# A change to a kernel

A Trainium2 kernel in raw Bass. Each change is traced through the code before it is run; then its result is given, and at the end why.

## The inputs

From the reference program:

~~~python
kernel_name = 'mk_xattn_seq_d1_seqx_r2_34e14f'
~~~

The reference program's inputs, by name, type and shape:

~~~text
x: float32 [8, 512, 1024]
ctx_2048: float32 [8, 512, 1024]
mask_BxS2_bf1: bool [8, 512]
L0_xattn_Wq: float32 [1024, 1024]
L0_xattn_Wk: float32 [1024, 1024]
L0_xattn_Wv: float32 [1024, 1024]
L0_xattn_Wo: float32 [1024, 1024]
L0_xattn_ln_gamma: float32 [1024]
L0_xattn_ln_beta: float32 [1024]
L0_xattn_gate: float32 [1]
~~~

## The kernel

This version passes the check below. Parts that the changes do not touch are left out, as marked.

~~~python
from contextlib import ExitStack
import numpy as np
import concourse.bass as bass
from concourse import mybir
F32 = mybir.dt.float32
F32R = mybir.dt.float32r
U8 = mybir.dt.uint8
ACT = mybir.ActivationFunctionType
ALU = mybir.AluOpType
P = 128
B, T, D = 8, 512, 1024
HD = 64
KT = D // P
PAIRS = D // P
TB = T // P
UNITS = 2 * TB
BY_V = KT // 2
SCALE = HD ** -0.5
EPS = 1e-5
BIG = 3.0e38
MASKED = -1.0e30
WQ, WK, WV, WO = range(4)
LAST = B * PAIRS - 1
FILL_S = (0, 4, 4, 4, 4, 4, 5, 5)
FILL_T = (4, 2, 2, 2, 2, 2, 2, 2)
FILL_GAP = (4, 12)
FILL_O = (1, 1, 1, 1, 1, 1, 2, 0)
assert sum(FILL_S) + sum(FILL_T) + sum(FILL_GAP) + sum(FILL_O) == 3 * 3 * KT
def xattn_kernel(nc, xT, ctx, mask, wts, gamma, beta, gate, yT):
    es = ExitStack()
    with es:
        def sb(name, shape, dt=F32):
            return es.enter_context(nc.sbuf_tensor(name, shape, dt))
        def bank(name):
            return es.enter_context(nc.psum_tensor(name, [P, T], F32))
        def sem(name):
            return es.enter_context(nc.semaphore(name))
# ... lines 38 to 40 left out
        a_hi, a_lo = sb("a_hi", [P, KT, T], F32R), sb("a_lo", [P, KT, T], F32R)
        w_raw = sb("w_raw", [P, 2, D])
        w_hi, w_lo = sb("w_hi", [P, 4, D], F32R), sb("w_lo", [P, 4, D], F32R)
        q_st = sb("q_st", [P, 2, T], F32R)
        k_st = sb("k_st", [P, 2, 2, T], F32R)
# ... lines 46 to 64 left out
        pv = [bank("pv0"), bank("pv1")]
        po = so + pv
        pj = [bank("pj0"), bank("pj1")]
        const_ld, x_ld, ctx_ld, mask_ld = sem("const_ld"), sem("x_ld"), sem("ctx_ld"), sem("mask_ld")
        x_first, ctx_first = ([sem(f"{n}_first{i}") for i in range(4)] for n in ("x", "ctx"))
        w_ld = [sem("w_ld0"), sem("w_ld1")]
        y_st, kx_done = sem("y_st"), sem("kx_done")
        so_read = sem("so_read")
        pl_done = sem("pl_done")
        rinv_done, ql_done, kl_done, vl_done = sem("rinv_done"), sem("ql_done"), sem("kl_done"), sem("vl_done")
        oadd_done, ol_done = sem("oadd_done"), sem("ol_done")
        mask_done = sem("mask_done")
        bn_done, stat_done = sem("bn_done"), sem("stat_done")
        xlv_done, alv_done = sem("xlv_done"), sem("alv_done")
        tg_done, exp_done, vt_done, vh_done = sem("tg_done"), sem("exp_done"), sem("vt_done"), sem("vh_done")
        qh_done, kh_done, ph_done = sem("qh_done"), sem("kh_done"), sem("ph_done")
        otmp_done, oh_done, whi_done = sem("otmp_done"), sem("oh_done"), sem("whi_done")
        xh_done, at_done, ah_done = sem("xh_done"), sem("at_done"), sem("ah_done")
        ident_done, nhalf_done, scale_done, wlo_done = (
            sem("ident_done"), sem("nhalf_done"), sem("scale_done"), sem("wlo_done"))
        factor_done = sem("factor_done")
        rstd_done, z_done, xlp_done, alp_done = sem("rstd_done"), sem("z_done"), sem("xlp_done"), sem("alp_done")
        s_done, vtr_done, t_done, pv_done, op_done = (
            sem("s_done"), sem("vtr_done"), sem("t_done"), sem("pv_done"), sem("op_done"))
        q_done, k_done, v_done, ct_done = sem("q_done"), sem("k_done"), sem("v_done"), sem("ct_done")
        def f32(ap):
            return ap.bitcast(F32)
        def at(i):
            return cx[:, :, i * P:(i + 1) * P]
        def blocks(ap):
            return ap.rearrange("p (s t) -> p s t", s=TB)
        lo_half, hi_half = slice(0, HD), slice(HD, P)
        def w_number(kind, k):
            return 4 * k + {WV: 5, WO: 6, WQ: 7, WK: 8}[kind]
        def w_slot(kind):
            return 1 if kind in (WV, WQ) else 0
        def w_loaded(kind, k):
            return 16 * (2 * k + {WV: 3, WQ: 4, WO: 4, WK: 5}[kind])
        block = es.enter_context(nc.Block())
        def run_loops(eng, body):
            with eng.Fori(0, B - 1) as b:
                with eng.Fori(0, PAIRS - 2) as j:
                    body(b * PAIRS + j, b, j, "plain")
                body(b * PAIRS + (PAIRS - 2), b, PAIRS - 2, "prepare")
                body(b * PAIRS + (PAIRS - 1), b, PAIRS - 1, "switch")
            with eng.Fori(0, PAIRS - 2) as j:
                body(j + (B - 1) * PAIRS, B - 1, j, "plain")
            body(LAST - 1, B - 1, PAIRS - 2, "plain")
            body(LAST, B - 1, PAIRS - 1, "last")
        @block.sync
        def _(sp):
            def load_w(kind, j, k):
                m, s = w_number(kind, k), w_slot(kind)
                sp.wait_ge(wlo_done, m - 1)
                sp.nop(nofuse=True)
                sp.dma_start(w_raw[:, s], wts[kind][bass.ds(j, 1)].rearrange("a p n -> p (a n)")).then_inc(w_ld[s], 16)
            def load_mask(b):
                sp.dma_start(mask_u8[:], mask[bass.ds(b, 1), :].to_broadcast((P, T))).then_inc(mask_ld, 16)
            sp.sem_inc(y_st, 16)
            sp.dma_start(w_raw[:, 0], wts[WQ][0]).then_inc(w_ld[0], 16)
            for s in range(TB):
                sp.dma_start(cx[:, s], ctx[0, s * P:(s + 1) * P]).then_inc(ctx_first[s], 16)
            sp.dma_start(gam[:], gamma).then_inc(const_ld, 16)
            sp.dma_start(bet[:], beta).then_inc(const_ld, 16)
            sp.dma_start(gate_in[:], gate.to_broadcast((P, 1))).then_inc(const_ld, 16)
            load_mask(0)
            for c in range(4):
                sp.dma_start(xy[:, 0, 2 * c:2 * c + 2].rearrange("p k t -> p (k t)"),
                             xT[0, :, c * 2 * T:(c + 1) * 2 * T]).then_inc(x_first[c], 16)
            sp.dma_start(w_raw[:, 1], wts[WK][0]).then_inc(w_ld[1], 16)
            for m, (kind, j) in enumerate([(WV, 0), (WQ, 1), (WK, 1)], 2):
                sp.wait_ge(wlo_done, m - 1)
                sp.dma_start(w_raw[:, m % 2], wts[kind][j]).then_inc(w_ld[m % 2], 16)
            def load_quarter(b, i):
                sp.wait_ge(y_st, b * 16 + 16)
                sp.wait_ge(alv_done, b * BY_V + BY_V)
                sp.wait_ge(alp_done, b * BY_V + BY_V)
                sp.nop(nofuse=True)
                sp.dma_start(xy[:, bass.ds((b + 1) % 2, 1), bass.ds(2 * i, 2)].rearrange("p a k t -> p (a k t)"),
                             xT[bass.ds(b + 1, 1), :, bass.ds(i * 2 * T, 2 * T)].rearrange("a p n -> p (a n)")
                             ).then_inc(x_ld, 16)
                sp.dma_start(cx[:, bass.ds(i, 1)].rearrange("p a d -> p (a d)"),
                             ctx[bass.ds(b + 1, 1), bass.ds(i * P, P)].rearrange("a p d -> p (a d)")
                             ).then_inc(ctx_ld, 16)
            def next_mask(b):
                sp.wait_ge(mask_done, b * 4 + 4)
                sp.nop(nofuse=True)
                load_mask(b + 1)
            def first_weights(j, k):
                load_w(WV, (j + 1) % PAIRS if isinstance(j, int) else j + 1, k)
                load_w(WO, j, k)
            def second_weights(j, k):
                load_w(WQ, (j + 2) % PAIRS if isinstance(j, int) else j + 2, k)
                load_w(WK, (j + 2) % PAIRS if isinstance(j, int) else j + 2, k)
                swap_k(k)
            def swap_k(k):
                sp.wait_ge(kl_done, k * 2 + 4)
                for h, (src, dst) in enumerate(((lo_half, hi_half), (hi_half, lo_half))):
                    for order in range(2):
                        sp.dma_start(f32(k_st[dst, h, order]), f32(k_st[src, h, 1 - order])).then_inc(kx_done, 16)
            def store_y(b):
                sp.wait_ge(so_read, (b + 1) * (16 * PAIRS) + 4)
                sp.nop(nofuse=True)
                sp.dma_start(yT[bass.ds(b, 1)].rearrange("a p n -> p (a n)"),
                             xy[:, bass.ds(b % 2, 1)].rearrange("p a k t -> p (a k t)")).then_inc(y_st, 16)
            def weights(j, k):
                first_weights(j, k)
                second_weights(j, k)
            def batch(b, first=False):
                k = b * PAIRS
                first_weights(0, k)
                if not first:
                    store_y(b - 1)
                second_weights(0, k)
                next_mask(b)
                with sp.Fori(1, 5) as j:
                    weights(j, j + k)
                    load_quarter(b, j - 1)
                for j in range(5, PAIRS):
                    weights(j, k + j)
            swap_k(-1)
            batch(0, first=True)
            with sp.Fori(1, B - 1) as b:
                batch(b)
            first_weights(0, LAST + 1 - PAIRS)
            store_y(B - 2)
            second_weights(0, LAST + 1 - PAIRS)
            with sp.Fori(1, PAIRS - 2) as j:
                weights(j, j + (B - 1) * PAIRS)
            weights(PAIRS - 2, LAST - 1)
            load_w(WO, PAIRS - 1, LAST)
            for n in range(KT):
                sp.wait_ge(so_read, B * (16 * PAIRS) + 4 - KT + n + 1)
                sp.dma_start(yT[B - 1, :, n * T:(n + 1) * T], xy[:, (B - 1) % 2, n]).then_inc(y_st, 16)
            sp.wait_ge(y_st, 16 * B + 16 * KT)
        @block.tensor
        def _(pe):
            def scores(k, u):
                h, t = divmod(u, TB)
                if u == 0:
                    pe.wait_ge(ql_done, k * 2 + 2)
                    pe.wait_ge(kx_done, k * 64 + 64)
                pe.wait_ge(so_read, k * 16 + (u + 1 if u < 2 else u + 3))
                for order in range(2):
                    mm = pe.matmul(so[u % 2][:], q_st[:, h, t * P:(t + 1) * P], k_st[:, h, order],
                                   start=order == 0, stop=order == 1)
                mm.then_inc(s_done, 1)
            def turn_v(k):
                pe.wait_ge(vt_done, k + 1)
                pe.wait_ge(ident_done, 2)
                for s in range(TB):
                    mm = pe.transpose(pj[0][:, s * P:(s + 1) * P], vt[:, s * P:(s + 1) * P], ident[:])
                mm.then_inc(vtr_done, 1)
            def turn_p(k, u, kind):
                h, s = divmod(u, TB)
                if s == 0:
                    pe.wait_ge(scale_done, k * UNITS + TB * (h + 1))
                pe.wait_ge(pl_done, k * UNITS + (u + 1))
                for t in range(TB):
                    mm = pe.transpose(pt[u % 2][:, t * P:(t + 1) * P], prob[:, h * TB + t, s * P:(s + 1) * P],
                                      ident[:])
                mm.then_inc(t_done, 1)
            def values(k, u):
                h, s = divmod(u, TB)
                if s == 0:
                    pe.wait_ge(vl_done, k + 1)
                pe.wait_ge(pl_done, k * UNITS + (u + 3))
                w = v_st[:, s, 2 * h:2 * h + 2].rearrange("p a d -> p (a d)")
                pe.matmul(pv[h][:], w, pt_hi[:, u % 2], start=s == 0, stop=False)
                pe.matmul(pv[h][:], w, pt_lo[:, u % 2], start=False, stop=s == TB - 1).then_inc(pv_done, 1)
            def partial_out(k, n, kind, stream):
                if n == 0:
                    pe.wait_ge(oh_done, k + 1)
                    pe.wait_ge(wlo_done, w_number(WO, k) + (0 if kind == "last" else 1))
                if n < 2:
                    pe.wait_ge(so_read, k * 16 + (UNITS + n + 3))
                if n >= 4:
                    pe.wait_ge(so_read, k * 16 + (UNITS + n + 1))
                cols = slice(n * P, (n + 1) * P)
                pe.matmul(po[n % 4][:], w_hi[:, WO, cols], o_hi[:], start=True, stop=False)
                pe.matmul(po[n % 4][:], w_lo[:, WO, cols], o_hi[:], start=False, stop=False)
                if n == 0:
                    take(stream, FILL_O[0])
                    pe.wait_ge(ol_done, k + 1)
                pe.matmul(po[n % 4][:], w_hi[:, WO, cols], o_lo[:], start=False, stop=True).then_inc(op_done, 1)
                if n:
                    take(stream, FILL_O[n])
            def projections(k, b, kind):
                first = isinstance(k, int) and k == -1
                for w, dst, done, s_hi, s_lo in ((WQ, pj[1], q_done, x_hi, x_lo), (WK, pj[0], k_done, a_hi, a_lo),
                                                 (WV, pj[1], v_done, a_hi, a_lo)):
                    if first:
                        pe.wait_ge(wlo_done, w + 1)
                        if w == WV:
                            pe.wait_ge(ql_done, 2)
                    elif w == WQ:
                        pe.wait_ge(wlo_done, k * 4 + 4)
                        pe.wait_ge(vt_done, k + 1)
                    elif w == WK:
                        pe.wait_ge(wlo_done, k * 4 + 5)
                        pe.wait_ge(vl_done, k + 1)
                    else:
                        pe.wait_ge(wlo_done, k * 4 + 6)
                        pe.wait_ge(ql_done, k * 2 + 4)
                    for i in range(KT):
                        if kind == "switch" and w != WV:
                            by_v, by_p = (xlv_done, xlp_done) if w == WQ else (alv_done, alp_done)
                            pe.wait_ge(by_v if i < BY_V else by_p, b * BY_V + (BY_V + i % BY_V + 1))
                        cols = slice(i * P, (i + 1) * P)
                        pe.matmul(dst[:], w_hi[:, w, cols], s_hi[:, i], start=i == 0, stop=False)
                        yield
                        pe.matmul(dst[:], w_hi[:, w, cols], s_lo[:, i], start=False, stop=False)
                        yield
                        mm = pe.matmul(dst[:], w_lo[:, w, cols], s_hi[:, i], start=False, stop=i == KT - 1)
                        if i == KT - 1:
                            mm.then_inc(done, 1)
                        yield
            def turn_ctx(k, b, i):
                if i == 0:
                    pe.wait_ge(z_done, b * TB + 2 * TB)
                if i < 2 and not (isinstance(k, int) and k == -1):
                    pe.wait_ge(pl_done, k * UNITS + (UNITS + 2))
                if i >= 2:
                    pe.wait_ge(at_done, b * KT + (KT + i - 1))
                for s in range(TB):
                    mm = pe.transpose(pt[i % 2][:, s * P:(s + 1) * P], cx[:, s, i * P:(i + 1) * P], ident[:])
                mm.then_inc(ct_done, 1)
            def take(stream, n):
                for _ in range(n):
                    next(stream, None)
            def body(k, b, j, kind):
                stream = iter(()) if kind == "last" else projections(k, b, kind)
                for u in range(UNITS):
                    scores(k, u)
                    if u == 0:
                        turn_v(k)
                    take(stream, FILL_S[u])
                if kind == "switch":
                    pe.wait_ge(at_done, b * KT + 2 * KT)
                for u in range(UNITS):
                    turn_p(k, u, kind)
                    take(stream, FILL_T[u])
                    if u:
                        values(k, u - 1)
                take(stream, FILL_GAP[0])
                values(k, UNITS - 1)
                take(stream, FILL_GAP[1])
                if kind == "prepare":
                    turn_ctx(k, b, 0)
                    turn_ctx(k, b, 1)
                for n in range(KT):
                    partial_out(k, n, kind, stream)
                    if kind == "prepare" and n + 2 < KT:
                        turn_ctx(k, b, n + 2)
            stream = projections(-1, -1, "switch")
            pe.wait_ge(ident_done, 2)
            for i in range(KT):
                turn_ctx(-1, -1, i)
                take(stream, 3)
            take(stream, 6 * KT)
            run_loops(pe, body)
        @block.scalar
        def _(act):
            def split_w(kind, k, number=None):
                s = w_slot(kind)
                act.wait_ge(w_ld[s], w_loaded(kind, k))
                if kind == WQ:
                    act.wait_ge(q_done, k + 2)
                if kind == WK:
                    act.wait_ge(k_done, k + 2)
                act.copy(w_hi[:, kind], w_raw[:, s]).then_inc(whi_done, 1)
            def split_wo(k, half):
                s, cols = w_slot(WO), slice(half * T, (half + 1) * T)
                if half == 0:
                    act.wait_ge(w_ld[s], w_loaded(WO, k))
                op = act.copy(w_hi[:, WO, cols], w_raw[:, s, cols])
                if half:
                    op.then_inc(whi_done, 1)
            def copy_vt(k):
                act.wait_ge(v_done, k + 1)
                act.copy(vt[:], pj[1][:]).then_inc(vt_done, 1)
            def exp(k, u):
                act.wait_ge(so_read, k * 16 + (u + 5))
                act.activation(prob[:, u], prob[:, u], ACT.Exp, bias=nmax[:, u:u + 1], scale=-1.0,
                               accum_out=rsum[:, u:u + 1]).then_inc(exp_done, 1)
            def v_high(k):
                act.wait_ge(vtr_done, k + 1)
                act.copy(v_st[:, :, 0:4:3], pj[0][:].rearrange("p (s h d) -> p s h d", s=TB, h=2)).then_inc(vh_done, 1)
            def q_high(k, h):
                if h == 0:
                    act.wait_ge(q_done, k + 2)
                half = hi_half if h else lo_half
                act.copy(q_st[half, h], pj[1][half]).then_inc(qh_done, 1)
            def k_high(k, h):
                if h == 0:
                    act.wait_ge(k_done, k + 2)
                half = hi_half if h else lo_half
                act.copy(k_st[half, h, 0], pj[0][half]).then_inc(kh_done, 1)
            def p_high(k, u):
                act.wait_ge(t_done, k * UNITS + (u + 1))
                act.copy(pt_hi[:, u % 2], pt[u % 2][:]).then_inc(ph_done, 1)
            def o_move(k, h):
                act.wait_ge(pv_done, k * UNITS + TB * (h + 1))
                src, dst = (lo_half, hi_half) if h else (hi_half, lo_half)
                act.copy(o_tmp[dst], pv[h][src]).then_inc(otmp_done, 1)
            def o_high(k):
                act.wait_ge(oadd_done, k * 2 + 2)
                act.copy(o_hi[:], o32[:]).then_inc(oh_done, 1)
            def x_high(k, b, i, parity):
                if isinstance(b, int) and b == -1:
                    act.wait_ge(x_first[i // 2], 16)
                elif i == 0:
                    act.wait_ge(x_ld, b * 64 + 64)
                    act.wait_ge(q_done, k + 2)
                    act.nop(nofuse=True)
                act.copy(x_hi[:, i], xy[:, bass.ds(parity, 1), i].rearrange("p a t -> p (a t)")).then_inc(xh_done, 1)
            def a_float(b, i):
                act.wait_ge(ct_done, b * KT + (KT + i + 1))
                act.activation(at(i), pt[i % 2][:].rearrange("p (s t) -> p s t", s=TB), ACT.Identity,
                               bias=bet[:, i:i + 1], scale=gam[:, i:i + 1]).then_inc(at_done, 1)
            def a_high(b, i):
                act.wait_ge(at_done, b * KT + (KT + i + 1))
                act.copy(blocks(a_hi[:, i]), at(i)).then_inc(ah_done, 1)
            def body(k, b, j, kind):
                last = kind == "last"
                copy_vt(k)
                v_high(k)
                for u in range(UNITS):
                    exp(k, u)
                    if kind == "switch":
                        if u < 6:
                            a_high(b, u)
                    elif u == 3 and not last:
                        split_w(WV, k)
                    if u == 6 and not last:
                        q_high(k, 0)
                for u in range(UNITS):
                    p_high(k, u)
                    if u == 1 and not last:
                        q_high(k, 1)
                    if kind == "switch" and u < 2:
                        a_high(b, 6 + u)
                    if kind == "switch" and u == 2:
                        split_w(WV, k)
                    if u in (3, 4):
                        split_wo(k, u - 3)
                    if u == UNITS - 1 and not last and kind != "prepare":
                        for h in range(2):
                            k_high(k, h)
                    if u == 5:
                        o_move(k, 0)
                    if kind == "prepare" and u:
                        x_high(k, b, u - 1, (b + 1) % 2)
                o_move(k, 1)
                o_high(k)
                if last:
                    return
                if kind == "prepare":
                    a_float(b, 0)
                    a_float(b, 1)
                    k_high(k, 0)
                    k_high(k, 1)
                    a_float(b, 2)
                    x_high(k, b, KT - 1, (b + 1) % 2)
                    a_float(b, 3)
                split_w(WQ, k)
                if kind == "prepare":
                    for i in range(4, KT):
                        a_float(b, i)
                split_w(WK, k)
            act.wait_ge(w_ld[0], 16)
            act.copy(w_hi[:, WQ], w_raw[:, 0]).then_inc(whi_done, 1)
            for i in range(KT):
                x_high(-1, -1, i, 0)
            act.wait_ge(const_ld, 48)
            act.activation(tg[:], gate_in[:], ACT.Tanh).then_inc(tg_done, 1)
            for i in range(KT):
                a_float(-1, i)
                if i == 1:
                    act.wait_ge(w_ld[1], 16)
                    act.copy(w_hi[:, WK], w_raw[:, 1]).then_inc(whi_done, 1)
            act.wait_ge(w_ld[0], 32)
            act.copy(w_hi[:, WV], w_raw[:, 0]).then_inc(whi_done, 1)
            q_high(-1, 0)
            q_high(-1, 1)
            act.wait_ge(w_ld[1], 32)
            act.copy(w_hi[:, WQ], w_raw[:, 1]).then_inc(whi_done, 1)
            for h in range(2):
                k_high(-1, h)
            act.wait_ge(w_ld[0], 48)
            act.copy(w_hi[:, WK], w_raw[:, 0]).then_inc(whi_done, 1)
            run_loops(act, body)
        @block.vector
        def _(dve):
            def row_max(k, u):
                dve.wait_ge(s_done, k * UNITS + (u + 1))
                dve.nop(nofuse=True)
                dve.wait_ge(mask_done, 4)
                dve.tensor_tensor_reduce(prob[:, u], so[u % 2][:], mask_add[:], -SCALE, BIG, ALU.add, ALU.min,
                                         nmax[:, u:u + 1]).then_inc(so_read, 1)
            def inverse_sums(k, i):
                dve.wait_ge(exp_done, k * UNITS + 2 * (i + 1))
                dve.reciprocal(rinv[:, 2 * i:2 * i + 2], rsum[:, 2 * i:2 * i + 2]).then_inc(rinv_done, 1)
            def v_low(k):
                dve.wait_ge(vh_done, k + 1)
                dve.tensor_tensor(v_st[:, :, 1:3], pj[0][:].rearrange("p (s h d) -> p s h d", s=TB, h=2),
                                  f32(v_st[:, :, 0:4:3]), ALU.subtract).then_inc(vl_done, 1)
            def q_low(k, h):
                dve.wait_ge(qh_done, k * 2 + (3 + h))
                src, dst = (hi_half, lo_half) if h else (lo_half, hi_half)
                dve.tensor_tensor(q_st[dst, h], pj[1][src], f32(q_st[src, h]), ALU.subtract).then_inc(ql_done, 1)
            def k_low(k, h):
                dve.wait_ge(kh_done, k * 2 + (3 + h))
                half = hi_half if h else lo_half
                dve.tensor_tensor(k_st[half, h, 1], pj[0][half], f32(k_st[half, h, 0]),
                                  ALU.subtract).then_inc(kl_done, 1)
            def p_low(k, u):
                dve.wait_ge(ph_done, k * UNITS + (u + 1))
                dve.tensor_tensor(pt_lo[:, u % 2], pt[u % 2][:], f32(pt_hi[:, u % 2]),
                                  ALU.subtract).then_inc(pl_done, 1)
            def o_add(k, h):
                dve.wait_ge(otmp_done, k * 2 + (h + 1))
                rows = hi_half if h else lo_half
                dve.tensor_tensor(o32[rows], pv[h][rows], o_tmp[rows], ALU.add).then_inc(oadd_done, 1)
            def o_low(k):
                dve.wait_ge(oh_done, k + 1)
                dve.tensor_tensor(o_lo[:], o32[:], f32(o_hi[:]), ALU.subtract).then_inc(ol_done, 1)
            def accumulate(k, n, parity):
                dve.wait_ge(op_done, k * KT + (n + 1))
                y = xy[:, bass.ds(parity, 1), n].rearrange("p a t -> p (a t)")
                dve.scalar_tensor_tensor(out=y, in0=po[n % 4][:], scalar=tg_b[:], in1=y,
                                         op0=ALU.mult, op1=ALU.add).then_inc(so_read, 1)
            def x_low(b, i, parity):
                dve.wait_ge(xh_done, b * KT + (KT + i + 1))
                dve.tensor_tensor(x_lo[:, i], xy[:, bass.ds(parity, 1), i].rearrange("p a t -> p (a t)"), f32(x_hi[:, i]),
                                  ALU.subtract).then_inc(xlv_done, 1)
            def a_low(b, i):
                dve.wait_ge(ah_done, b * KT + (KT + i + 1))
                dve.tensor_tensor(blocks(a_lo[:, i]), at(i), f32(blocks(a_hi[:, i])), ALU.subtract).then_inc(alv_done, 1)
            def build_mask(b, step):
# ... lines 505 to 511 left out
                if step == 2:
                    dve.wait_ge(mask_done, b * 4 + 6)
                    dve.tensor_scalar(some[:], best[:], 0.0, None, ALU.is_ge).then_inc(mask_done, 1)
                if step == 3:
                    dve.wait_ge(mask_done, b * 4 + 7)
                    dve.reciprocal(some_inv[:], some[:]).then_inc(mask_done, 1)
            def row_stats(b, i):
                s, half = divmod(i, 2)
                if isinstance(b, int) and b == -1:
                    dve.wait_ge(ctx_first[s], 16)
                elif i == 0:
                    dve.wait_ge(ctx_ld, b * 64 + 64)
                dve.bn_stats(bn[:, s, half], cx[:, s, half * T:(half + 1) * T]).then_inc(bn_done, 1)
            def row_moments(b):
                dve.wait_ge(bn_done, b * 3 * TB + 5 * TB)
                dve.nop(nofuse=True)
                for s in range(TB):
                    dve.bn_aggr(mv[:, s], bn[:, s].rearrange("p a c -> p (a c)")).then_inc(bn_done, 1)
                dve.wait_ge(bn_done, b * 3 * TB + 6 * TB)
                dve.tensor_scalar(nmean[:], mv[:, :, 0], -1.0, None, ALU.mult).then_inc(stat_done, 1)
                dve.tensor_scalar(vpe[:], mv[:, :, 1], EPS, None, ALU.add).then_inc(stat_done, 1)
            def body(k, b, j, kind):
                last = kind == "last"
                parity = b % 2
                for u in range(UNITS):
                    row_max(k, u)
                    if u == 1:
                        v_low(k)
                    if u in (3, 5, 7):
                        inverse_sums(k, (u - 3) // 2)
                    if kind == "prepare" and u >= 2:
                        row_stats(b, u - 2)
                    if kind == "switch" and 2 <= u < 2 + BY_V:
                        a_low(b, u - 2)
                if not last:
                    q_low(k, 0)
                inverse_sums(k, 3)
                for u in range(UNITS):
                    p_low(k, u)
                    if u == 1 and not last:
                        q_low(k, 1)
                    if kind == "prepare" and u < 2:
                        row_stats(b, UNITS - 2 + u)
                    if kind == "prepare" and u == 2:
                        row_moments(b)
                    if u == 5:
                        o_add(k, 0)
                    if kind == "switch" and u in (2, 3, 4, 6):
                        build_mask(b, (2, 3, 4, 6).index(u))
                if not last and kind != "prepare":
                    k_low(k, 0)
                    k_low(k, 1)
                o_add(k, 1)
                o_low(k)
                for n in range(KT):
                    accumulate(k, n, parity)
                    if kind == "prepare" and n < 2:
                        k_low(k, n)
                    if kind == "prepare" and 2 <= n < 2 + BY_V:
                        x_low(b, n - 2, (b + 1) % 2)
# ... lines 572 to 592 left out
            for h in range(2):
                k_low(-1, h)
            run_loops(dve, body)
        @block.gpsimd
        def _(pool):
            def scale_rows(k, u):
                if u % 2 == 0:
                    pool.wait_ge(rinv_done, k * 4 + (u // 2 + 1))
                    pool.nop(nofuse=True)
                pool.tensor_scalar(prob[:, u], prob[:, u], rinv[:, u:u + 1], 1.0, ALU.mult,
                                   ALU.mult).then_inc(scale_done, 1)
            def split_w(kind, k, less=0):
                pool.wait_ge(whi_done, w_number(kind, k) + (1 - less))
                pool.tensor_tensor(w_lo[:, kind], w_raw[:, w_slot(kind)], f32(w_hi[:, kind]),
                                   ALU.subtract).then_inc(wlo_done, 1)
            def norm_rows(b, blocks=range(TB)):
                pool.wait_ge(stat_done, b * 2 + 4)
                pool.tensor_tensor(rstd[:], vpe[:], nhalf[:], ALU.pow).then_inc(rstd_done, 1)
                pool.wait_ge(rstd_done, b + 2)
                pool.nop(nofuse=True)
                for s in blocks:
                    pool.tensor_scalar(cx[:, s], cx[:, s], nmean[:, s:s + 1], rstd[:, s:s + 1], ALU.add,
                                       ALU.mult).then_inc(z_done, 1)
            def x_low(b, i, parity):
                pool.wait_ge(xh_done, b * KT + (KT + i + 1))
                pool.nop(nofuse=True)
                pool.tensor_tensor(x_lo[:, i], xy[:, bass.ds(parity, 1), i].rearrange("p a t -> p (a t)"),
                                   f32(x_hi[:, i]), ALU.subtract).then_inc(xlp_done, 1)
            def a_low(b, i):
                pool.wait_ge(ah_done, b * KT + (KT + i + 1))
                pool.tensor_tensor(blocks(a_lo[:, i]), at(i), f32(blocks(a_hi[:, i])),
                                   ALU.subtract).then_inc(alp_done, 1)
            def batch_factor(b):
                pool.wait_ge(mask_done, b * 4 + 8)
                pool.wait_ge(so_read, b * (16 * PAIRS) + (16 * PAIRS + 4))
                pool.nop(nofuse=True)
                pool.tensor_scalar(tg_b[:], tg[:], some[:], some_inv[:], ALU.mult, ALU.mult).then_inc(factor_done, 1)
                pool.wait_ge(factor_done, b + 2)
            def body(k, b, j, kind):
                for u in range(UNITS):
                    scale_rows(k, u)
                    if kind == "switch" and u in (3, 5, 7):
                        a_low(b, BY_V + (u - 3) // 2)
                if kind == "last":
                    return split_w(WO, k, less=1)
                if kind == "switch":
                    a_low(b, KT - 1)
                split_w(WV, k)
                if kind == "prepare":
                    norm_rows(b)
                split_w(WO, k)
                if kind == "prepare":
                    for i in range(BY_V, KT):
                        x_low(b, i, (b + 1) % 2)
                split_w(WQ, k)
                split_w(WK, k)
                if kind == "switch":
                    batch_factor(b)
            pool.memset(ident[:], 0.0).then_inc(ident_done, 1)
            pool.memset(nhalf[:], -0.5).then_inc(nhalf_done, 1)
            pool.wait_ge(ident_done, 1)
            pool.affine_select(out=ident[:], in_=ident[:], compare_op=ALU.not_equal, fill=1.0, base=0,
                               pattern=[[-1, P]], channel_multiplier=1).then_inc(ident_done, 1)
            pool.wait_ge(nhalf_done, 1)
            def split_first(m, kind):
                pool.wait_ge(whi_done, m + 1)
                pool.tensor_tensor(w_lo[:, kind], w_raw[:, m % 2], f32(w_hi[:, kind]),
                                   ALU.subtract).then_inc(wlo_done, 1)
            split_first(0, WQ)
            norm_rows(-1, range(2, TB))
            for i in range(BY_V, KT):
                x_low(-1, i, 0)
            split_first(1, WK)
            for i in range(BY_V, KT):
                a_low(-1, i)
            for m, kind in ((2, WV), (3, WQ), (4, WK)):
                split_first(m, kind)
            pool.wait_ge(tg_done, 1)
            batch_factor(-1)
            run_loops(pool, body)
def kernel(**inputs):
    import concourse.bacc as bacc
    from concourse.bass_utils import run_bass_kernel_spmd
    def arr(name):
        return np.asarray(inputs[name])
    def lay(a):
        return np.ascontiguousarray(a)
    def projection(w):
        return lay(w.reshape(PAIRS, P, KT, P).transpose(0, 3, 2, 1)).reshape(PAIRS, P, D)
    arrays = {
        "xT": lay(arr("x").reshape(B, T, KT, P).transpose(0, 3, 2, 1)).reshape(B, P, KT * T),
        "ctx": lay(arr("ctx_2048")),
        "mask": lay(arr("mask_BxS2_bf1")).view(np.uint8),
        "wq": projection(arr("L0_xattn_Wq")),
        "wk": projection(arr("L0_xattn_Wk")),
        "wv": projection(arr("L0_xattn_Wv")),
        "wo": lay(arr("L0_xattn_Wo").T).reshape(PAIRS, P, D),
        "gamma": lay(arr("L0_xattn_ln_gamma").reshape(KT, P).T),
        "beta": lay(arr("L0_xattn_ln_beta").reshape(KT, P).T),
        "gate": lay(arr("L0_xattn_gate").reshape(1, 1)),
    }
    nc = bacc.Bacc("TRN2", target_bir_lowering=False, num_devices=1)
    t = {n: nc.dram_tensor(f"in_{n}", a.shape, mybir.dt.from_np(a.dtype), kind="ExternalInput").ap()
         for n, a in arrays.items()}
    y = nc.dram_tensor("out_y", (B, P, KT * T), F32, kind="ExternalOutput").ap()
    xattn_kernel(nc, t["xT"], t["ctx"], t["mask"], [t["wq"], t["wk"], t["wv"], t["wo"]],
                 t["gamma"], t["beta"], t["gate"], y)
    r = run_bass_kernel_spmd(nc, [{f"in_{n}": a for n, a in arrays.items()}], core_ids=[0])
    out = np.asarray(r.results[0]["out_y"]).reshape(B, P, KT, T).transpose(0, 3, 2, 1)
    return np.ascontiguousarray(out).reshape(B, T, D)
~~~

## The check

Each version is built for the chip and then run in the instruction-level simulator with its race detector on. The run must end, and the outputs must be finite and agree with the reference within bounds. A version can fail by a data race, a semaphore race, a deadlock, NaN or inf, wrong values, a read of memory that it has not written, or a refusal by the build. The simulator fills memory that was never written with NaN and refuses most reads of bytes that still belong to an earlier tile. The race detector takes semaphore waits and drains, with what follows from them, as order. Queue order serves between TensorE's matmuls and transposes, except in the row-tile case below; on another engine it does not order a compute instruction's write after an earlier compute instruction's read, whatever the distance. It also counts as data races, when nothing orders them, two engines on one PSUM bank and 32-partition quadrant, reads included; two matmuls from different row tiles of one tiling mode into one bank and quadrant; and two Pool instructions in which different Q7 cores both read or both write the same 16 partitions, the cores being counted from each operand's start partition. A wait on an engine's compute instruction covers its earlier compute instructions. Most reads of SBUF or PSUM bytes last written under another tensor's name are refused, padding included.

## Change 1, to the kernel above

~~~diff
--- before.py
+++ after.py
@@ -21,12 +21,13 @@
 MASKED = -1.0e30
 WQ, WK, WV, WO = range(4)
 LAST = B * PAIRS - 1
+SPLITS = 4 * PAIRS
 FILL_S = (0, 4, 4, 4, 4, 4, 5, 5)
 FILL_T = (4, 2, 2, 2, 2, 2, 2, 2)
 FILL_GAP = (4, 12)
 FILL_O = (1, 1, 1, 1, 1, 1, 2, 0)
 assert sum(FILL_S) + sum(FILL_T) + sum(FILL_GAP) + sum(FILL_O) == 3 * 3 * KT
-def xattn_kernel(nc, xT, ctx, mask, wts, gamma, beta, gate, yT):
+def xattn_kernel(nc, xT, ctx, mask, wts, gamma, beta, gate, yT, kept_hi, kept_lo):
     es = ExitStack()
     with es:
         def sb(name, shape, dt=F32):
@@ -68,6 +69,8 @@
         const_ld, x_ld, ctx_ld, mask_ld = sem("const_ld"), sem("x_ld"), sem("ctx_ld"), sem("mask_ld")
         x_first, ctx_first = ([sem(f"{n}_first{i}") for i in range(4)] for n in ("x", "ctx"))
         w_ld = [sem("w_ld0"), sem("w_ld1")]
+        w_out = sem("w_out")
+        w_in = [sem(f"w_in{n}") for n in range(4)]
         y_st, kx_done = sem("y_st"), sem("kx_done")
         so_read = sem("so_read")
         pl_done = sem("pl_done")
@@ -95,14 +98,32 @@
             return ap.rearrange("p (s t) -> p s t", s=TB)
         lo_half, hi_half = slice(0, HD), slice(HD, P)
         def w_number(kind, k):
+            if kind == WO and isinstance(k, int) and k == PAIRS - 1:
+                return SPLITS - 1
             return 4 * k + {WV: 5, WO: 6, WQ: 7, WK: 8}[kind]
         def w_slot(kind):
             return 1 if kind in (WV, WQ) else 0
         def w_loaded(kind, k):
+            if kind == WO and isinstance(k, int) and k == PAIRS - 1:
+                return 16 * (2 * k + 3)
             return 16 * (2 * k + {WV: 3, WQ: 4, WO: 4, WK: 5}[kind])
+        def w_pair(kind, k):
+            return k + {WV: 1, WO: 0, WQ: 2, WK: 2}[kind]
+        def splits(kind, b, k):
+            if not (isinstance(b, int) and b <= 0):
+                return False
+            if not isinstance(k, int):
+                return True
+            return w_pair(kind, k) < PAIRS
+        def w_arrived(pair):
+            return pair * 32 - 32 * (PAIRS - 1)
         block = es.enter_context(nc.Block())
         def run_loops(eng, body):
-            with eng.Fori(0, B - 1) as b:
+            with eng.Fori(0, PAIRS - 2) as j:
+                body(j, 0, j, "plain")
+            body(PAIRS - 2, 0, PAIRS - 2, "prepare")
+            body(PAIRS - 1, 0, PAIRS - 1, "switch")
+            with eng.Fori(1, B - 1) as b:
                 with eng.Fori(0, PAIRS - 2) as j:
                     body(b * PAIRS + j, b, j, "plain")
                 body(b * PAIRS + (PAIRS - 2), b, PAIRS - 2, "prepare")
@@ -113,11 +134,29 @@
             body(LAST, B - 1, PAIRS - 1, "last")
         @block.sync
         def _(sp):
-            def load_w(kind, j, k):
+            def keep_w(kind, j):
+                row = bass.ds(j, 1)
+                sp.dma_start(kept_hi[kind, row].rearrange("a p n -> p (a n)"), f32(w_hi[:, kind])).then_inc(w_out, 16)
+                sp.dma_start(kept_lo[kind, row].rearrange("a p n -> p (a n)"), f32(w_lo[:, kind])).then_inc(w_out, 16)
+            def load_raw(kind, j, k, kept_kind, kept_j):
                 m, s = w_number(kind, k), w_slot(kind)
                 sp.wait_ge(wlo_done, m - 1)
                 sp.nop(nofuse=True)
                 sp.dma_start(w_raw[:, s], wts[kind][bass.ds(j, 1)].rearrange("a p n -> p (a n)")).then_inc(w_ld[s], 16)
+                keep_w(kept_kind, kept_j)
+            def load_kept(kind, j, k):
+                if kind == WV:
+                    sp.wait_ge(v_done, k + 1)
+                elif kind == WO:
+                    sp.wait_ge(op_done, k * KT)
+                elif kind == WQ:
+                    sp.wait_ge(q_done, k + 2)
+                else:
+                    sp.wait_ge(k_done, k + 2)
+                sp.nop(nofuse=True)
+                row = bass.ds(j, 1)
+                sp.dma_start(f32(w_hi[:, kind]), kept_hi[kind, row].rearrange("a p n -> p (a n)")).then_inc(w_in[kind], 16)
+                sp.dma_start(f32(w_lo[:, kind]), kept_lo[kind, row].rearrange("a p n -> p (a n)")).then_inc(w_in[kind], 16)
             def load_mask(b):
                 sp.dma_start(mask_u8[:], mask[bass.ds(b, 1), :].to_broadcast((P, T))).then_inc(mask_ld, 16)
             sp.sem_inc(y_st, 16)
@@ -135,6 +174,7 @@
             for m, (kind, j) in enumerate([(WV, 0), (WQ, 1), (WK, 1)], 2):
                 sp.wait_ge(wlo_done, m - 1)
                 sp.dma_start(w_raw[:, m % 2], wts[kind][j]).then_inc(w_ld[m % 2], 16)
+                keep_w((WQ, WK, WV)[m - 2], 0)
             def load_quarter(b, i):
                 sp.wait_ge(y_st, b * 16 + 16)
                 sp.wait_ge(alv_done, b * BY_V + BY_V)
@@ -150,12 +190,21 @@
                 sp.wait_ge(mask_done, b * 4 + 4)
                 sp.nop(nofuse=True)
                 load_mask(b + 1)
+            def after(j, n):
+                return (j + n) % PAIRS if isinstance(j, int) else j + n
+            def first_raw(j, k):
+                load_raw(WV, j + 1, k, WQ, j + 1)
+                load_raw(WO, j, k, WK, j + 1)
+            def second_raw(j, k):
+                load_raw(WQ, j + 2, k, WV, j + 1)
+                load_raw(WK, j + 2, k, WO, j)
+                swap_k(k)
             def first_weights(j, k):
-                load_w(WV, (j + 1) % PAIRS if isinstance(j, int) else j + 1, k)
-                load_w(WO, j, k)
+                load_kept(WV, after(j, 1), k)
+                load_kept(WO, j, k)
             def second_weights(j, k):
-                load_w(WQ, (j + 2) % PAIRS if isinstance(j, int) else j + 2, k)
-                load_w(WK, (j + 2) % PAIRS if isinstance(j, int) else j + 2, k)
+                load_kept(WQ, after(j, 2), k)
+                load_kept(WK, after(j, 2), k)
                 swap_k(k)
             def swap_k(k):
                 sp.wait_ge(kl_done, k * 2 + 4)
@@ -170,11 +219,35 @@
             def weights(j, k):
                 first_weights(j, k)
                 second_weights(j, k)
-            def batch(b, first=False):
+            def raw_weights(j, k):
+                first_raw(j, k)
+                second_raw(j, k)
+            def first_batch():
+                raw_weights(0, 0)
+                next_mask(0)
+                with sp.Fori(1, 5) as j:
+                    raw_weights(j, j)
+                    load_quarter(0, j - 1)
+                raw_weights(5, 5)
+                k = PAIRS - 2
+                load_raw(WV, k + 1, k, WQ, k + 1)
+                load_raw(WO, k, k, WK, k + 1)
+                sp.wait_ge(wlo_done, SPLITS - 2)
+                keep_w(WV, k + 1)
+                second_weights(k, k)
+                k = PAIRS - 1
+                sp.wait_ge(wlo_done, SPLITS - 1)
+                sp.dma_start(w_raw[:, w_slot(WO)], wts[WO][k]).then_inc(w_ld[w_slot(WO)], 16)
+                keep_w(WO, k - 1)
+                load_kept(WV, 0, k)
+                second_weights(k, k)
+                sp.wait_ge(wlo_done, SPLITS)
+                keep_w(WO, k)
+                sp.wait_ge(w_out, 32 * SPLITS)
+            def batch(b):
                 k = b * PAIRS
                 first_weights(0, k)
-                if not first:
-                    store_y(b - 1)
+                store_y(b - 1)
                 second_weights(0, k)
                 next_mask(b)
                 with sp.Fori(1, 5) as j:
@@ -183,7 +256,7 @@
                 for j in range(5, PAIRS):
                     weights(j, k + j)
             swap_k(-1)
-            batch(0, first=True)
+            first_batch()
             with sp.Fori(1, B - 1) as b:
                 batch(b)
             first_weights(0, LAST + 1 - PAIRS)
@@ -191,8 +264,9 @@
             second_weights(0, LAST + 1 - PAIRS)
             with sp.Fori(1, PAIRS - 2) as j:
                 weights(j, j + (B - 1) * PAIRS)
-            weights(PAIRS - 2, LAST - 1)
-            load_w(WO, PAIRS - 1, LAST)
+            first_weights(PAIRS - 2, LAST - 1)
+            swap_k(LAST - 1)
+            load_kept(WO, PAIRS - 1, LAST)
             for n in range(KT):
                 sp.wait_ge(so_read, B * (16 * PAIRS) + 4 - KT + n + 1)
                 sp.dma_start(yT[B - 1, :, n * T:(n + 1) * T], xy[:, (B - 1) % 2, n]).then_inc(y_st, 16)
@@ -232,10 +306,13 @@
                 w = v_st[:, s, 2 * h:2 * h + 2].rearrange("p a d -> p (a d)")
                 pe.matmul(pv[h][:], w, pt_hi[:, u % 2], start=s == 0, stop=False)
                 pe.matmul(pv[h][:], w, pt_lo[:, u % 2], start=False, stop=s == TB - 1).then_inc(pv_done, 1)
-            def partial_out(k, n, kind, stream):
+            def partial_out(k, b, n, kind, stream):
                 if n == 0:
                     pe.wait_ge(oh_done, k + 1)
-                    pe.wait_ge(wlo_done, w_number(WO, k) + (0 if kind == "last" else 1))
+                    if splits(WO, b, k):
+                        pe.wait_ge(wlo_done, w_number(WO, k) + 1)
+                    else:
+                        pe.wait_ge(w_in[WO], w_arrived(k))
                 if n < 2:
                     pe.wait_ge(so_read, k * 16 + (UNITS + n + 3))
                 if n >= 4:
@@ -257,14 +334,18 @@
                         pe.wait_ge(wlo_done, w + 1)
                         if w == WV:
                             pe.wait_ge(ql_done, 2)
+                    else:
+                        if kind == "switch" or not (isinstance(b, int) and b == 0):
+                            pe.wait_ge(w_in[w], w_arrived(k + 1))
+                        else:
+                            pe.wait_ge(wlo_done, k * 4 + {WQ: 4, WK: 5, WV: 6}[w])
+                    if first:
+                        pass
                     elif w == WQ:
-                        pe.wait_ge(wlo_done, k * 4 + 4)
                         pe.wait_ge(vt_done, k + 1)
                     elif w == WK:
-                        pe.wait_ge(wlo_done, k * 4 + 5)
                         pe.wait_ge(vl_done, k + 1)
                     else:
-                        pe.wait_ge(wlo_done, k * 4 + 6)
                         pe.wait_ge(ql_done, k * 2 + 4)
                     for i in range(KT):
                         if kind == "switch" and w != WV:
@@ -313,7 +394,7 @@
                     turn_ctx(k, b, 0)
                     turn_ctx(k, b, 1)
                 for n in range(KT):
-                    partial_out(k, n, kind, stream)
+                    partial_out(k, b, n, kind, stream)
                     if kind == "prepare" and n + 2 < KT:
                         turn_ctx(k, b, n + 2)
             stream = projections(-1, -1, "switch")
@@ -325,18 +406,24 @@
             run_loops(pe, body)
         @block.scalar
         def _(act):
-            def split_w(kind, k, number=None):
+            def split_w(kind, b, k):
+                if not splits(kind, b, k):
+                    return
                 s = w_slot(kind)
                 act.wait_ge(w_ld[s], w_loaded(kind, k))
+                act.wait_ge(w_out, w_number(kind, k) * 32 - 96)
                 if kind == WQ:
                     act.wait_ge(q_done, k + 2)
                 if kind == WK:
                     act.wait_ge(k_done, k + 2)
                 act.copy(w_hi[:, kind], w_raw[:, s]).then_inc(whi_done, 1)
-            def split_wo(k, half):
+            def split_wo(b, k, half):
+                if not splits(WO, b, k):
+                    return
                 s, cols = w_slot(WO), slice(half * T, (half + 1) * T)
                 if half == 0:
                     act.wait_ge(w_ld[s], w_loaded(WO, k))
+                    act.wait_ge(w_out, w_number(WO, k) * 32 - 96)
                 op = act.copy(w_hi[:, WO, cols], w_raw[:, s, cols])
                 if half:
                     op.then_inc(whi_done, 1)
@@ -395,7 +482,7 @@
                         if u < 6:
                             a_high(b, u)
                     elif u == 3 and not last:
-                        split_w(WV, k)
+                        split_w(WV, b, k)
                     if u == 6 and not last:
                         q_high(k, 0)
                 for u in range(UNITS):
@@ -405,9 +492,9 @@
                     if kind == "switch" and u < 2:
                         a_high(b, 6 + u)
                     if kind == "switch" and u == 2:
-                        split_w(WV, k)
+                        split_w(WV, b, k)
                     if u in (3, 4):
-                        split_wo(k, u - 3)
+                        split_wo(b, k, u - 3)
                     if u == UNITS - 1 and not last and kind != "prepare":
                         for h in range(2):
                             k_high(k, h)
@@ -427,11 +514,11 @@
                     a_float(b, 2)
                     x_high(k, b, KT - 1, (b + 1) % 2)
                     a_float(b, 3)
-                split_w(WQ, k)
+                split_w(WQ, b, k)
                 if kind == "prepare":
                     for i in range(4, KT):
                         a_float(b, i)
-                split_w(WK, k)
+                split_w(WK, b, k)
             act.wait_ge(w_ld[0], 16)
             act.copy(w_hi[:, WQ], w_raw[:, 0]).then_inc(whi_done, 1)
             for i in range(KT):
@@ -448,10 +535,12 @@
             q_high(-1, 0)
             q_high(-1, 1)
             act.wait_ge(w_ld[1], 32)
+            act.wait_ge(w_out, 32)
             act.copy(w_hi[:, WQ], w_raw[:, 1]).then_inc(whi_done, 1)
             for h in range(2):
                 k_high(-1, h)
             act.wait_ge(w_ld[0], 48)
+            act.wait_ge(w_out, 64)
             act.copy(w_hi[:, WK], w_raw[:, 0]).then_inc(whi_done, 1)
             run_loops(act, body)
         @block.vector
@@ -601,8 +690,10 @@
                     pool.nop(nofuse=True)
                 pool.tensor_scalar(prob[:, u], prob[:, u], rinv[:, u:u + 1], 1.0, ALU.mult,
                                    ALU.mult).then_inc(scale_done, 1)
-            def split_w(kind, k, less=0):
-                pool.wait_ge(whi_done, w_number(kind, k) + (1 - less))
+            def split_w(kind, b, k):
+                if not splits(kind, b, k):
+                    return
+                pool.wait_ge(whi_done, w_number(kind, k) + 1)
                 pool.tensor_tensor(w_lo[:, kind], w_raw[:, w_slot(kind)], f32(w_hi[:, kind]),
                                    ALU.subtract).then_inc(wlo_done, 1)
             def norm_rows(b, blocks=range(TB)):
@@ -634,18 +725,18 @@
                     if kind == "switch" and u in (3, 5, 7):
                         a_low(b, BY_V + (u - 3) // 2)
                 if kind == "last":
-                    return split_w(WO, k, less=1)
+                    return
                 if kind == "switch":
                     a_low(b, KT - 1)
-                split_w(WV, k)
+                split_w(WV, b, k)
                 if kind == "prepare":
                     norm_rows(b)
-                split_w(WO, k)
+                split_w(WO, b, k)
                 if kind == "prepare":
                     for i in range(BY_V, KT):
                         x_low(b, i, (b + 1) % 2)
-                split_w(WQ, k)
-                split_w(WK, k)
+                split_w(WQ, b, k)
+                split_w(WK, b, k)
                 if kind == "switch":
                     batch_factor(b)
             pool.memset(ident[:], 0.0).then_inc(ident_done, 1)
@@ -695,8 +786,9 @@
     t = {n: nc.dram_tensor(f"in_{n}", a.shape, mybir.dt.from_np(a.dtype), kind="ExternalInput").ap()
          for n, a in arrays.items()}
     y = nc.dram_tensor("out_y", (B, P, KT * T), F32, kind="ExternalOutput").ap()
+    kept = {n: nc.dram_tensor(f"kept_{n}", (4, PAIRS, P, D), F32, kind="Internal").ap() for n in ("hi", "lo")}
     xattn_kernel(nc, t["xT"], t["ctx"], t["mask"], [t["wq"], t["wk"], t["wv"], t["wo"]],
-                 t["gamma"], t["beta"], t["gate"], y)
+                 t["gamma"], t["beta"], t["gate"], y, kept["hi"], kept["lo"])
     r = run_bass_kernel_spmd(nc, [{f"in_{n}": a for n, a in arrays.items()}], core_ids=[0])
     out = np.asarray(r.results[0]["out_y"]).reshape(B, P, KT, T).transpose(0, 3, 2, 1)
     return np.ascontiguousarray(out).reshape(B, T, D)
~~~

### Trace

1. The hunks in order.
- Constants and signature: `SPLITS = 4 * PAIRS` = 32; two new DRAM arguments, `kept_hi` and `kept_lo`.
- Semaphores: `w_out` is one semaphore; `w_in` is four, one per kind.
- `w_number` and `w_loaded` get a case for WO at k = 7. `w_pair`, `splits` and `w_arrived` are new.
- `run_loops`: batch 0 is peeled.
- SP helpers: `keep_w` stores `w_hi`/`w_lo` to DRAM, `load_raw` replaces `load_w`, and `load_kept` fills `w_hi`/`w_lo` from DRAM.
- SP prologue: three `keep_w` calls are added.
- SP batches: `first_batch` is new, `batch` loses `first`, and the tail uses kept weights.
- PE: `partial_out` and `projections` wait on `wlo_done` or `w_in`.
- ACT: the splits are conditional, with `w_out` waits added.
- Pool: the splits are conditional, and the last one goes.
- Host: two Internal DRAM tensors of (4, 8, 128, 1024) fp32.

2. Do the split numbers still form one sequence? Prologue: WQ0=0, WK0=1, WV0=2, WQ1=3, WK1=4. k=0 gives WV1=5, WO0=6, WQ2=7, WK2=8. k=5 gives 25..28 (WV6, WO5, WQ7, WK7). At k=6, WV7=29 and WO6=30; `w_pair` gives 8 for WQ and WK, so neither splits. At k=7 only WO splits, and the special case returns 31. That makes 32 splits, which agrees with `SPLITS`.

3. Raw slots. Slot 0 loads are WQ0, WV0, WK1, then WO and WK for k=0..5, which makes 15. WO6 is the 16th: 16*(12+4)=256, correct. WO7 is the 17th: 16*(14+3)=272, correct. WO7 reuses the slot of number 30 and waits for `wlo_done` >= 31, so that reader has finished. Slot 1 for WV7 is 16*(12+3)=240, and the count is 2+13=15 loads, correct.

4. Does each `keep_w` name the finished split? `load_raw` waits for `wlo_done` >= m-1, so numbers up to m-2 are complete. m=5 keeps WQ1 (3), m=6 keeps WK1 (4), m=7 keeps WV1 (5), m=8 keeps WO0 (6). For j=5, m=28 keeps WO5 (26). At k=6, m=29 keeps WQ7 (27) and m=30 keeps WK7 (28). Then `SPLITS - 2` = 30 keeps WV7 (29), 31 keeps WO6 (30), and 32 keeps WO7 (31). All 32 pairs are stored, in number order.

5. Arrival counts. `w_arrived(8)` = 256-224 = 32. The first WQ and WK kept loads are issued at k=6, WV at k=7, WO at k=8, and each adds 32. PE at k=7 waits for pair 8 with `kind == "switch"`, and at k=8 waits for WO with `w_arrived(8)` = 32. Could a later load of the same kind fill the wait? The next WV load waits for `v_done` >= k+1, which PE raises only after its wait on the earlier arrival; WO waits for `op_done` in the same way. Each `w_in` wait takes the full total of what can be in flight, so these are sound. At the end the last WQ and WK kept loads are at k=61 (pair 63), which the last PE stream at k=62 uses.

6. Is there a cycle? SP at k=7 waits for `wlo_done` >= 31, which is WO6, split in body 6 on ACT and Pool. `load_kept(WQ)` at k=6 waits for `q_done` >= 8, reached in PE body 6. Its SP predecessor `wlo_done` >= 30 needs WV7, split early in ACT body 6. The SP swap at k=6 follows. `load_kept(WV, 0, 7)` needs `v_done` >= 8, from body 6. WO7 is split by ACT at u = 3, 4 of body 7 and needs `w_out` >= 31*32-96 = 896, that is, 28 pairs; 31 have been issued before then. The final `w_out` wait of 1024 has 32 pairs behind it. No cycle appears.

7. Operand legality: the stores and loads use `f32(...)` on the `w_hi`/`w_lo` side and the kept tensors are fp32, so no dtype cast is asked of the SP queue. 128 partitions of 4 KiB rows give few descriptors. The kept tensors are written at each row before they are read, and `sp.wait_ge(w_out, 32 * SPLITS)` stands before batch 1. The two kept loads of k=6 and the two of k=7 come before that wait; they read pairs 0 and 1, kept long before.

8. Now the prologue on `w_out`. SP runs `wait_ge(wlo_done, 1)`, loads WV0, and `keep_w(WQ, 0)` issues two DMAs of +16 each. Then it runs `wait_ge(wlo_done, 2)`, loads WQ1, and `keep_w(WK, 0)` issues two more. Nothing between them waits for the first two. `wlo_done` reaches 2 from Pool's split of WK0, which does not depend on any store.

9. ACT then runs `act.wait_ge(w_out, 32)` before overwriting `w_hi[:, WQ]`. Which increments can meet 32? Its preceding wait, `w_ld[1]` >= 32, is for the WQ1 load, and `keep_w(WK, 0)` is issued immediately after that load with no dependence on ACT. Four DMAs, 64 increments in total, can be in flight at this wait. The Trainium skill's DMA page states that completion is not FIFO per issuing engine, that each of up to 16 SDMA engines adds its own +1, and that two in-flight DMAs sharing one semaphore can pass a partial wait before the earlier one has landed. So 32 can be made of parts of WQ0's two stores and parts of WK0's. The question of a wait met by different increments does not close here.

10. The same shape recurs. `act.wait_ge(w_out, 64)` before WK1 can be met with WV0's stores, issued after `wlo_done` >= 3. In the loop, `w_number * 32 - 96` asks for m-3 pairs while SP may already have issued pair m-3 and beyond. The other shared totals in the printed code are whole totals (`const_ld` 48, `kx_done` 64 per k), while the staggered first loads have separate semaphores `x_first` and `ctx_first`. `w_out` lacks that separation.

11. Is the lag itself right? WV1 is m=5 and its wait is 64: pairs 0 and 1. The previous content of `w_hi[:, WV]` is WV0, number 2, which needs 96. The lag of four fits every other overwrite (3 after 0, 4 after 1, 7 after 3), but WV goes from 2 to 5. `w_ld[1]` >= 48 belongs to a later DMA and does not prove that the earlier store finished. So the store of WV0 and ACT's copy in body 0 are unordered: a data race, later than step 9.

12. The kept reloads: at k=6, `load_kept(WQ, ...)` waits only for `q_done` >= 8 and then writes `w_hi[:, WQ]`, which the store of WQ7 (number 27) reads. ACT's waits up to then cover numbers 0..26 (30*32-96 = 864 for WO6). The two DMAs share a queue, which orders nothing as to completion. This is a further data race, at the end of batch 0. WV7's store before `load_kept(WV, 0, 7)` has the same gap.

13. `build_mask` is partly left out; its printed steps are unchanged and nothing here rests on it.

14. Ranking. The arithmetic of numbers, slots and arrivals holds. The first fault met is the partial wait on `w_out` in the ACT prologue, which increments of two unordered store pairs can satisfy on every schedule, so a semaphore race is forecast. The missing order on WV0's store at m=5 and on the reloads at k=6 would show as data races, should the shared semaphore not be reported first.

Verdict before the run: it fails with a semaphore race (chance of passing: 8 in 100).

### Result

The version failed with a data race.

~~~text
RaceCondition: Single-core race (core 0)
WRITE(w_hi) without proper synchronization with prior op READ(w_hi) that updates w_out to 976, but this WRITE only waited on w_out >= 960. The prior op is SDMA packets on HWDGE queue of SP (qSPDynamicHW) engines 0,1,2,3,4,5,6,7,8,9,10,11,12,13,14,15 (#149 on engine 0).
Prior Instruction I-275 :  SP DMACopy out=[dt.float32@kept_hi_set+3932160:[[1024, 128], [1, 1024]]] in=[dt.float32@w_hi_set+3072:[[4096, 128], [1, 1024]]] queue=qSPDynamicHW mode=Copy oob_is_err=True cce_op=AluOpType.bypass single_packet=False ant_dge_precooked=True  update:S[w_out]+=16
Current Instruction I-3521 : ACT TensorCopy wait:S[w_out]>=896 out=[dt.float32r@w_hi_set+3072:[[4096, 128], [1, 512]]] in=[dt.float32@w_raw_set:[[2048, 128], [1, 512]]] 
~~~

## Trying a fix

The write is ACT's first-half copy of WO7 (offset 3072, columns 0 to 511). The earlier read is the `kept_hi` store of WO6: 3932160 is 30 * 131072, pair 30. Its increment takes `w_out` from 960 to 976. WO7 is split 31, so the explicit wait is 31 * 32 - 96 = 896. SP issues the WO7 raw load after the stores through number 29, so `w_ld` and ring order give 960. `keep_w(WO, k - 1)` follows that load. The lag in `split_wo` fails because WO7 directly follows WO6; elsewhere one kind's numbers lie at least three apart, and `w_ld` covers stores through m - 3, WV0's included. WO7 needs all 31 earlier pairs, 992; ACT's `whi_done` then carries the order to Pool's `w_lo` write. Waiting at the copy keeps SP's load order.

~~~diff
--- before.py
+++ after.py
@@ -424,5 +424,8 @@
                 if half == 0:
                     act.wait_ge(w_ld[s], w_loaded(WO, k))
-                    act.wait_ge(w_out, w_number(WO, k) * 32 - 96)
+                    if isinstance(k, int) and k == PAIRS - 1:
+                        act.wait_ge(w_out, 32 * (SPLITS - 1))
+                    else:
+                        act.wait_ge(w_out, w_number(WO, k) * 32 - 96)
                 op = act.copy(w_hi[:, WO, cols], w_raw[:, s, cols])
                 if half:
~~~

The wait for 992 covers both stores of WO6. It is a whole total: pair 31 is stored only after `wlo_done` reaches 32, which needs this copy. SP issues pair 30 after `wlo_done` 31 and work of body 6, so no cycle appears. The kept reloads follow the stores in ring order. The remaining risk is a semaphore race on the earlier partial waits, or a fault in batch 1; the run had already passed those earlier waits, so passing is likely. Chance of passing: 82 in 100.

The patched version passed the check.

The pass confirms that waiting for 992 orders both WO6 stores before the copy of WO7, so the patch cures the fault. The patched version was not run on a chip. It gives up only the overlap of that copy with the WO6 stores; kept weights and every other lag stay. The other `w_out` waits were left as they were, and no second place needs mending.

## Why change 1 failed

The deciding rule, as the message applies it: an engine's write over bytes that a DMA issued by SP reads must be ordered after that read, by a wait on the DMA's completion or on something ordered after it. The Trainium skill's DMA page gives the full completion count, not an intermediate value, as the proof that a DMA has finished. Before the change no DMA read `w_hi`, so these copies needed no order against a DMA's read of it. Nothing orders ACT's copy after the new read, so a chip could keep WO7 bytes as WO6 and spoil later batches; how often is not run.

The trace in hindsight. Step 11 went wrong: "The lag of four fits every other overwrite". WO7 was never tried, though step 2 had WO6 = 30 and WO7 = 31, and step 6 computed 896, "28 pairs", only as a deadlock check.

Steps 9 and 11 named the `w_ld` wait beside the `w_out` wait but denied or missed what it proves, and step 10 left it out. The DMA page says a semaphore increment lands only after every earlier write from that SDMA engine. With 128-partition transfers on all 16 engines, `w_ld` full for load m covers stores issued before it, up to m-3, their increments of `w_out` included. That orders WQ0, WK0, and WV0 at m = 5, so the alleged early races are not there, and the patched version passes with those waits unchanged.

Step 7 miscounted: k = 7 issues three kept loads before the final `w_out` wait (WV 0, WQ 1 and WK 1), not two. Step 14's "on every schedule" was unsupported even by step 9.

Step 12's reloads share queue and engines with the stores they follow. Within one ring a later packet's write comes after an earlier packet's read, so those reloads are ordered; the patched version adds no wait there and passes.

To carry over. When a wait on a shared running count uses a constant lag, compute for every overwrite, above all the last ones where the sequence thins out, the number of the overwritten item's store. Then check whether a neighbouring wait on a later DMA of the same queue over the same engines already covers it.
